# A change to a kernel

A Trainium2 kernel in raw Bass. Each change is traced through the code before it is run; then its result is given, and at the end why.

## The inputs

From the reference program:

~~~python
kernel_name = 'mk_decoder_preln_d1_seqx_r4_9d57a5'
~~~

The reference program's inputs, by name, type and shape:

~~~text
x: float32 [8, 256, 1024]
ctx_4096: float32 [8, 256, 1024]
L0_attn_Win: float32 [128, 1024]
L0_attn_bin: float32 [128]
L0_attn_ln1_w: float32 [4, 128]
L0_attn_ln1_b: float32 [4, 128]
L0_attn_phz_re: float32 [4, 128]
L0_attn_phz_im: float32 [4, 128]
L0_attn_lc_re: float32 [4, 128]
L0_attn_lc_im: float32 [4, 128]
L0_attn_sc_lin: float32 [4, 128]
L0_attn_ln2_w: float32 [4, 128]
L0_attn_ln2_b: float32 [4, 128]
L0_attn_W1: float32 [4, 512, 128]
L0_attn_b1: float32 [4, 512]
L0_attn_W2: float32 [4, 128, 512]
L0_attn_b2: float32 [4, 128]
L0_attn_lnl_w: float32 [128]
L0_attn_lnl_b: float32 [128]
L0_attn_Wout: float32 [1024, 128]
L0_attn_bout: float32 [1024]
L0_xattn_conv_w: float32 [1, 2, 7]
L0_xattn_bn_gamma: float32 [1]
L0_xattn_bn_beta: float32 [1]
L0_ffn_gate_w: float32 [1024, 8]
L0_ffn_expert_w: float32 [8, 1024, 1024]
~~~

## The kernel

This version passes the check below. Parts that the changes do not touch are left out, as marked.

~~~python
from contextlib import ExitStack
import concourse.bass as bass
from concourse import mybir
F32 = mybir.dt.float32
I32 = mybir.dt.int32
U32 = mybir.dt.uint32
BF16 = mybir.dt.bfloat16
ALU = mybir.AluOpType
ACT = mybir.ActivationFunctionType
AX = mybir.AxisListType
ds = bass.ds
P = 128
BANK = 512
EPS = 1e-5
FLT_MAX = 3.4028234663852886e38
# ... lines 16 to 19 left out
def decoder_kernel(nc, x, ctx_map, w_in, b_in, ln1_w, ln1_b, phz_re, phz_im, lc_re, lc_im, sc_lin, ln2_w, ln2_b,
                   w1, b1, w2, b2, lnl_w, lnl_b, w_out, b_out, conv_w, bn_gamma, bn_beta, gate_w, expert_w, out):
    B, S, D = x.shape
# ... lines 23 to 25 left out
    E = gate_w.shape[1]
    N = B * S
    NT = N // P
    KD = D // P
# ... lines 30 to 39 left out
    SLOTS = 2 * N // P + E - 1
    IN_FLIGHT = 3
    QP = 32
    QK = P // QP
    QD = D // QK
    NMISC = 3
    TAPS = conv_w.shape[2]
# ... lines 47 to 53 stand in the diff
            return ctx.enter_context(nc.sbuf_tensor(name, shape, dt))
        def sem(name):
            return ctx.enter_context(nc.semaphore(name))
        X = sb("X", [P, NT, D])
        Xf = X[:, :, :].rearrange("p t d -> p (t d)")
        T = sb("T", [P, KD, N])
        Tf = T[:, :, :].rearrange("p k n -> p (k n)")
        M = sb("M", [P, KD, N], mybir.dt.bfloat16)
        H = sb("H", [P, N])
        nat = sb("nat", [P, TPC, D])
        natf = nat[:, :, :].rearrange("p u d -> p (u d)")
        fin = sb("fin", [P, 2, CW])
# ... lines 66 to 72 stand in the diff
        pos_half = sb("pos_half", [P, NT])
        late = sb("late", [P, 2 * D])
        wout_t, bout_b = late[:, 0:D], late[:, D:2 * D]
        gate = sb("gate", [P, KD, E])
# ... lines 77 to 103 left out
        iota_lane = sb("iota_lane", [P, P])
        iota_slot = sb("iota_slot", [P, SLOTS])
        rev_e = sb("rev_e", [P, NT, E])
        step_t = sb("step_t", [P, E, NT])
        later_t = sb("later_t", [P, E * NT])
        tok1 = sb("tok1", [P, NT])
        spare = sb("spare", [P, 1])
        quarter = sb("quarter", [P, 1])
# ... lines 112 to 117 left out
        const_ready = sem("const_ready")
        set_pe = sem("set_pe")
# ... lines 120 to 126 stand in the diff
        io_step = io[:, 384:512].rearrange("p (e t) -> p e t", e=E)
        io_tok, io_spare, io_part = io[:, 512:528], io[:, 528:529], io[:, 529:530]
        held = sem("held")
        def hold(eng, done, n):
            eng.wait_ge(done, n)
            eng.sem_inc(held, 1)
# ... lines 133 to 138 left out
        def load_row(sp, t):
            if t >= RQ + EARLY:
                sp.wait_ge(x1_done, 2 * (t - RQ) + 2)
            sp.dma_start(X[:, t, :], x2d[t * P:(t + 1) * P, :]).then_inc(x_in[t % RQ], 16)
# ... lines 143 to 164 left out
        def ln_stats(dve, m, t):
# ... lines 166 to 168 left out
            v.bn_stats(st6[:, u, 6:12], X[:, t, BANK:D]).then_inc(ln_stat, 1)
# ... lines 170 to 285 left out
        with nc.Block() as block:
# ... lines 287 to 347 left out
            def _(pool):
# ... lines 349 to 386 left out
                def turn_out(v):
                    hold(pool, scanned, v + 1)
                    g.tensor_tensor(by_seq(b_buf, v), by_seq(b_buf, v), sin_t[:, v // CH:v // CH + 1, :].to_broadcast([P, BPC, S]), ALU.mult).then_inc(b_back, 1)
# ... lines 390 to 434 left out
                g.memset(ident[:, :], 0.0).then_inc(const_ready, 1)
                g.memset(ones[:, :], 1.0).then_inc(const_ready, 1)
                g.memset(ewide[:, :], 0.0).then_inc(const_ready, 1)
# ... lines 438 to 447 stand in the diff
                g.iota(io_lane, [[1, P]], base=0, channel_multiplier=0).then_inc(const_ready, 1)
                g.iota(io_slot, [[1, SLOTS]], base=0, channel_multiplier=0).then_inc(const_ready, 1)
                g.iota(io_rev, [[0, NT], [-1, E]], base=E, channel_multiplier=0).then_inc(const_ready, 1)
                g.iota(io_step, [[0, E], [P, NT]], base=0, channel_multiplier=0).then_inc(const_ready, 1)
                g.iota(io_tok, [[P, NT]], base=1, channel_multiplier=1).then_inc(const_ready, 1)
                g.iota(io_spare, [[0, 1]], base=N + 1, channel_multiplier=1).then_inc(const_ready, 1)
                g.iota(io_part, [[0, 1]], base=0, channel_multiplier=1).then_inc(const_ready, 1)
# ... lines 455 to 459 left out
                for dst, val in ((c_low, LOW), (c_width, HIGH - LOW), (c_one, 1.0), (c_aim, AIM_S), (c_inv, -1.0)):
                    ins = g.memset(dst, val)
                ins.then_inc(sel_pool, 1)
# ... lines 463 to 487 left out
            def _(pe):
# ... lines 489 to 540 left out
                def back(v, first, last):
                    if first == 0:
                        pe.wait_ge(w2_set, v // CH + 1)
                        if v >= 1:
                            pe.wait_ge(h_out, v)
                    for t in range(first, last):
                        pe.wait_ge(hid_act, v * FT + t + 1)
                        mm = nc.tensor.matmul(bank[OB][:, :], w2c[v // CH % 2][:, t, :], hid[:, v % 2, t, :], start=(t == 0), stop=(t == FT - 1))
                    if last == FT:
                        mm.then_inc(o_mm, 1)
                def fill(b, n):
# ... lines 552 to 599 left out
                def embed(q):
# ... lines 601 to 604 left out
                        embedded(t)
                    pe.wait_ge(e_rt, q + 1)
# ... lines 607 to 613 stand in the diff
                nc.tensor.matmul(bank[1][:, 0:NL], center[:, :], layer_par[:, :, B2], start=True, stop=True)
                nc.tensor.matmul(bank[1][:, NL:NL + 1], center[:, :], block_par[:, 0:1], start=True, stop=True).then_inc(set_pe, 1)
# ... lines 616 to 666 left out
            def _(act):
# ... lines 668 to 680 left out
                def copies(b, n):
# ... lines 682 to 684 left out
                    a.activation(tile_y(b, slice(2 * n, 2 * n + 2)), bank[TURN][:, :].rearrange("p (k s) -> p k s", k=2), ACT.Copy,
                                 scale=-1.0).then_inc(ctx_set, 1)
# ... lines 687 to 791 left out
            def _(dve):
# ... lines 793 to 906 left out
                n_link = [0]
                def link(ins):
                    n_link[0] += 1
                    ins.then_inc(set_dve, 1)
                    dve.wait_ge(set_dve, n_link[0])
                def x_stats(q):
                    for u in range(TPC):
# ... lines 914 to 916 left out
                        v_.bn_stats(st6[:, u, 6:12], x_row(t)[:, BANK:D]).then_inc(e_stat, 1)
# ... lines 918 to 928 left out
                def banded(ins):
                    n_band[0] += 1
                    ins.then_inc(tab_dve, 1)
                    dve.wait_ge(tab_dve, n_band[0])
                def taps(c):
                    if c == 0:
                        dve.wait_ge(ld_misc, NMISC * 16)
                    banded(v_.tensor_scalar(band[:, c, :], ewide[:, 0:3 * P], convw[:, c * TAPS:c * TAPS + 1], None, ALU.mult))
# ... lines 937 to 943 stand in the diff
                link(v_.tensor_copy(layer_par[:, :, B1:B1 + FT], bank[0][:, 40:56].rearrange("p (l t) -> p l t", l=NL)))
# ... lines 945 to 948 left out
                v_.bn_stats(st6[:, 0, 6:12], nat[:, 0, BANK:D]).then_inc(win_cent, 1)
# ... lines 950 to 952 left out
                v_.tensor_scalar(nat[:, 0, :], nat[:, 0, :], mv[:, 0, 0:1], None, ALU.subtract).then_inc(win_cent, 1)
# ... lines 954 to 1070 left out
            def _(sp):
                missed = sp.value_load(off_i[0:1, 0:1], min_val=0, max_val=P)
                with sp.If(missed > 0):
                    sp.sem_inc(all_tp, 1)
                    with sp.Fori(0, B) as b:
                        sp.wait_ge(all_tp, b + 1)
                        sp.dma_start(cin_all, ctx_map[ds(b, 1), :, :].rearrange("a (h p) l -> p (a h) l", p=P)).then_inc(all_in, 16)
            @block.tensor
            def _(pe):
                missed = pe.value_load(off_i[0:1, 0:1], min_val=0, max_val=P)
                with pe.If(missed > 0):
                    with pe.Fori(0, B) as b:
                        pe.wait_ge(all_in, b * 16 + 16)
                        pe.wait_ge(all_w, b * 5 + 1)
                        for k in range(KD):
                            for h in range(CT):
                                mm = nc.tensor.transpose(bank[k // 2][:, (k % 2) * S + h * P:(k % 2) * S + (h + 1) * P],
                                                         cin_all[:, h, k * P:(k + 1) * P], ident[:, :])
                        mm.then_inc(all_tp, 1)
# ... lines 1090 to 1115 left out
        KU = KD // 2
# ... lines 1117 to 1125 left out
        logits = sb("logits", [P, NT, E])
# ... lines 1127 to 1131 left out
        p1_mm = sem("p1_mm")
# ... lines 1133 to 1147 left out
        def in_late(*shape):
# ... lines 1149 to 1154 left out
            flat = late[:, lo - n:lo]
# ... lines 1156 to 1165 left out
        g_part = in_late(E)
        known = in_late(NT, E)
# ... lines 1168 to 1173 stand in the diff
        wslot = Tf.rearrange("p (w k n) -> p w k n", w=2, k=KD)
        out_init = sem("out_init")
        w_in_sem = [sem(f"w_in{w}") for w in range(2)]
        nrm_st = [sem(f"nrm_st{u}") for u in range(2)]
        gmul, gm_first, gm_done, back_mm, x2_done = (sem(n) for n in ("gmul", "gm_first", "gm_done", "back_mm", "x2_done"))
        l_mm, l_set, ln_nb, p1_cp, p1_tp, gs_mm = (sem(n) for n in ("l_mm", "l_set", "ln_nb", "p1_cp", "p1_tp", "gs_mm"))
        BACK, P1_BANK, P2_BANK = (0, 1, 6, 7), 2, 3
# ... lines 1181 to 1188 left out
        def wait_gated(eng, b, n):
            if b == 0:
                eng.wait_ge(gm_first, n + 1)
            else:
                eng.wait_ge(gm_done, 2 * (b - 1) + n + 1)
        with nc.Block() as block:
            @block.sync
            def _(sp):
                for t in range(EARLY, NT):
                    load_row(sp, t)
                for b in range(B):
                    for h in range(CT):
                        t = b * CT + h
# ... lines 1202 to 1209 stand in the diff
                    sp.dma_start(wslot[:, w, :, :], expert_src(w)).then_inc(w_in_sem[w], 16)
            @block.gpsimd
            def _(pool):
                for t in range(NT):
                    ln_pow(pool, 0, t)
                pool.wait_ge(g_dve, 7)
                nc.gpsimd.tensor_tensor(grs[:, :], gvar[:, :], neg_half[:, 0:2], ALU.pow).then_inc(g_pool, 1)
                for n in range(2):
                    gated_half(nc.gpsimd, 1, n, pool.wait_ge).then_inc(gm_done, 1)
                for b in range(B):
                    if b + 2 < B:
                        for n in range(2):
                            gated_half(nc.gpsimd, b + 2, n, pool.wait_ge).then_inc(gm_done, 1)
                    for h in range(CT):
                        ln_pow(pool, 1, b * CT + h)
            @block.tensor
            def _(pe):
# ... lines 1227 to 1259 left out
                nc.tensor.matmul(bank[1][:, 0:2], ones[:, :], gsum[:, :], start=True, stop=True).then_inc(g_pe, 1)
                pe.wait_ge(g_dve, 6)
                nc.tensor.matmul(bank[6][:, 0:2], ones[:, :], gsum[:, :], start=True, stop=True).then_inc(g_pe, 1)
                first_part(pe, 2, KU, KD)
                first_part(pe, 3, 0, KU)
                def back(b):
                    for n in range(2):
                        wait_gated(pe, b, n)
                        for h in range(CT):
                            if b > 0:
                                pe.wait_ge(x2_done, 4 * (b - 1) + 2 * n + h + 1)
                            for j in range(KU):
                                mm = nc.tensor.transpose(bank[BACK[2 * h + n]][:, j * P:(j + 1) * P], T[:, n * KU + j, b * S + h * P:b * S + (h + 1) * P], ident[:, :])
                            mm.then_inc(back_mm, 1)
                def first_turned(c):
                    pe.wait_ge(p1_cp, c + 1)
                    for u in range(GROUP // P):
                        t = c * (GROUP // P) + u
                        mm = nc.tensor.transpose(bank[P1_BANK][:, t * E:(t + 1) * E], by_expert[c % 2][:, u * P:(u + 1) * P], ident[0:E, 0:E])
                    mm.then_inc(p1_tp, 1)
# ... lines 1280 to 1285 stand in the diff
                            mm = nc.tensor.matmul(bank[P2_BANK][:, t * E:(t + 1) * E], T[:, k, t * P:(t + 1) * P], gate[:, k, :], start=(k == 0), stop=(k == KD - 1))
                    mm.then_inc(l_mm, 1)
                back(0)
                first_part(pe, 3, KU, KD)
# ... lines 1290 to 1302 stand in the diff
                def copies(b, first, last):
                    for k in range(first, last):
                        act.wait_ge(x1_tp, (CT * b + 1) * KU + k // 2 + 1)
                        a.activation(T[:, k, b * S:(b + 1) * S], bank[TB[k // 2]][:, (k % 2) * S:(k % 2 + 1) * S], ACT.Copy,
                                     accum_out=totals[:, k, b:b + 1]).then_inc(t_set, 1)
                def sums(n):
# ... lines 1309 to 1312 left out
                    for k in range(KU):
                        ins = a.activation(junk[k], crux[n % 2][:, k, :], ACT.Copy, accum_out=pooled[:, 1, 0, h * KU + k, b:b + 1])
                    ins.then_inc(cr_sum, 1)
# ... lines 1316 to 1328 left out
                def gates_of(b):
                    if b >= 2:
                        act.sem_inc(held, 1)
                        wait_gated(act, b - 2, 1)
                        act.sem_inc(held, 1)
                    else:
                        hold(act, g_dve, 11)
                    for k in range(KD):
                        ins = a.activation(gsel[b % 2][:, k, :], M[:, k, b * S:(b + 1) * S], ACT.Identity,
                                           scale=z[:, 0, k * B + b:k * B + b + 1], bias=z[:, 1, k * B + b:k * B + b + 1])
                        if k % KU == KU - 1:
                            ins.then_inc(gmul, 1)
                def normed(t):
# ... lines 1342 to 1345 left out
                    a.activation(by_quarter[h], X[:, t, :].rearrange("p (k i a) -> p k i a", i=QK, k=KD), ACT.Identity,
                                 scale=rstd_of(1, t), bias=back_of(1, t)).then_inc(ln_out, 1)
                gates_of(0)
                gates_of(1)
                for b in range(B):
                    if b + 2 < B:
                        gates_of(b + 2)
# ... lines 1353 to 1360 stand in the diff
                def crucial(n):
                    hold(dve, t_set, (n // CT) * KD + (n % CT + 1) * KU)
# ... lines 1363 to 1365 left out
                    for k in range(KU):
                        ins = v.tensor_tensor_reduce(crux[n % 2][:, k, :], unit(T, n)[:, k, :], unit(M, n)[:, k, :], 1.0, -FLT_MAX, ALU.mult, ALU.max,
                                                     pool_at(0, n)[:, k:k + 1])
                    ins.then_inc(cr_mul, 1)
                def maxima(n):
# ... lines 1371 to 1373 left out
                    for k in range(KU):
                        ins = v.tensor_tensor_reduce(rest[:, k, :], unit(T, n)[:, k, :], crux[n % 2][:, k, :], 1.0, -FLT_MAX, ALU.subtract, ALU.max,
                                                     pool_at(1, n)[:, k:k + 1])
                    ins.then_inc(re_max, 1)
                def normed(t):
# ... lines 1379 to 1381 left out
                    v.tensor_scalar(ring[t % 2], X[:, t, :], mean_of(0, t), rstd_of(0, t), ALU.subtract, ALU.mult).then_inc(ln_out, 1)
# ... lines 1383 to 1393 left out
                dve.wait_ge(t_set, KD * B)
                dve.wait_ge(cr_sum, UNITS)
                hold(dve, re_max, UNITS)
                v.tensor_tensor(avg[1], totals, avg[0], ALU.subtract).then_inc(av_set, 1)
# ... lines 1398 to 1401 left out
                n_link = [0]
                def link(ins):
                    n_link[0] += 1
                    ins.then_inc(g_dve, 1)
                    dve.wait_ge(g_dve, n_link[0])
# ... lines 1407 to 1425 left out
                def then(ins):
                    n_then[0] += 1
                    ins.then_inc(l_set, 1)
                    dve.wait_ge(l_set, n_then[0])
                def over_e(ap):
                    return ap.unsqueeze(2).to_broadcast([P, NT, E])
# ... lines 1432 to 1455 left out
                def behind(b):
                    for h in range(CT):
                        back_shift(CT * b + h)
                for b in range(B):
# ... lines 1460 to 1466 left out
                    if b == 2:
                        dve.wait_ge(gs_mm, 1)
                        then(v.tensor_copy(g_all, bank[P1_BANK][:, NT * E:NT * E + E]))
                        dve.wait_ge(p1_tp, 4)
                        then(v.tensor_tensor(std, ve_all(0), rs_all(0), ALU.mult))
# ... lines 1472 to 1633 stand in the diff
        xgt = [Xf[:, (3 + u) * D:(4 + u) * D].rearrange("p (k n) -> p k n", k=KD) for u in range(IN_FLIGHT)]
        xg_blocks = [xg[u].rearrange("p (c k a) -> p c k a", c=QK, k=KD) for u in range(IN_FLIGHT)]
        xgt_blocks = [xgt[u].rearrange("p k (c b) -> p c k b", c=QK) for u in range(IN_FLIGHT)]
# ... lines 1637 to 1639 left out
        col_s = [sb(f"col_s{u}", [P, QK], U32) for u in range(IN_FLIGHT)]
        col_d = [sb(f"col_d{u}", [P, 1], U32) for u in range(IN_FLIGHT)]
        col_p = [sb(f"col_p{u}", [P, 1]) for u in range(IN_FLIGHT)]
# ... lines 1643 to 1654 stand in the diff
                        sp.wait_ge(tile_mm, used)
                        sp.dma_start(wslot[:, w, :, :], expert_w[ds(i * 2 + w + 2, 1), :, :].rearrange("a (k p) n -> p (a k) n", p=P)).then_inc(w_in_sem[w], 16)
                    for w in range(2):
                        sp.wait_ge(w_in_sem[w], i * 16 + 32)
                        sp.sem_inc(w_ready, 1)
            @block.gpsimd
            def _(pool):
# ... lines 1662 to 1667 left out
                def scatter(j, u, first=False):
# ... lines 1669 to 1672 left out
                    pool.sem_inc(held, 1)
                    g.indirect_dma_start(out=out[:, :], out_offset=bass.IndirectOffsetOnAxis(ap=col_d[u][:, 0:1], axis=0),
# ... lines 1675 to 1681 stand in the diff
                    gather(IN_FLIGHT + u, u)
                    scatter(u, u, first=u == 0)
# ... lines 1684 to 1697 left out
            def _(pe):
                def products(i, u):
# ... lines 1700 to 1706 left out
                    for n in range(2):
                        for k in range(KD):
                            mm = nc.tensor.matmul(bank[2 * u + n][:, :], xgt[u][:, k, :],
# ... lines 1710 to 1715 stand in the diff
                used = pe.value_load(end_i[0:1, E - 1:E], min_val=1, max_val=SLOTS + 1)
# ... lines 1717 to 1720 left out
            def _(act):
                def first_half(j, u):
                    act.wait_ge(y_mm, j + 1)
                    act.wait_ge(cols_set, j + 1)
                    nc.scalar.activation(yv[u][:, 0:BANK], bank[2 * u][:, :], ACT.Copy, scale=col_p[u][:, 0:1]).then_inc(y_act, 1)
                act.sem_inc(y_act, IN_FLIGHT)
                with act.Fori(0, ITER) as i:
                    for u in range(IN_FLIGHT):
                        first_half(i * IN_FLIGHT + u, u)
                used = act.value_load(end_i[0:1, E - 1:E], min_val=1, max_val=SLOTS + 1)
                for u, j in enumerate(LAST):
                    with act.If(used > j + 1):
                        first_half(j, u)
            @block.vector
            def _(dve):
# ... lines 1736 to 1741 left out
                def sources(j, u):
                    if not isinstance(j, int) or j >= IN_FLIGHT:
                        dve.wait_ge(xg_tp, j - IN_FLIGHT + 1)
                    v.tensor_copy(col_s[u][:, :], src_i[:, ds(j, 1), :].rearrange("p a c -> p (a c)")).then_inc(src_set, 1)
                def columns(j, u):
                    v.tensor_copy(col_d[u][:, :], dst_i[:, ds(j, 1)])
                    v.tensor_copy(col_p[u][:, :], pair_p[:, ds(j, 1)]).then_inc(cols_set, 1)
                def second_half(j, u):
                    dve.wait_ge(cols_set, j + 1)
                    dve.wait_ge(tile_mm, j + 2)
                    v.tensor_scalar(yv[u][:, BANK:D], bank[2 * u + 1][:, :], col_p[u][:, 0:1], None, ALU.mult).then_inc(y_dve, 1)
# ... lines 1753 to 1758 stand in the diff
                    sources(u + IN_FLIGHT, u)
# ... lines 1760 to 1808 left out
~~~

## The check

Each version is built for the chip and then run in the instruction-level simulator with its race detector on. The run must end, and the outputs must be finite and agree with the reference within bounds. A version can fail by a data race, a semaphore race, a deadlock, NaN or inf, wrong values, a read of memory that it has not written, or a refusal by the build. The simulator fills memory that was never written with NaN and refuses most reads of bytes that still belong to an earlier tile.

## Change 1, to the kernel above

~~~diff
--- before.py
+++ after.py
@@ -47,7 +47,7 @@
     HALF = TAPS // 2
     assert DM == P and SLOTS % IN_FLIGHT == 0 and D == 2 * BANK
     x2d = x.rearrange("b s d -> (b s) d")
-    x_nrm = nc.dram_tensor("x_nrm", [N, D], F32, kind="Internal").ap()
+    x_nrm = nc.dram_tensor("x_nrm", [N + 1, D], F32, kind="Internal").ap()
     ctx = ExitStack()
     with ctx:
         def sb(name, shape, dt=F32):
@@ -66,7 +66,7 @@
         bank = [ctx.enter_context(nc.psum_tensor(f"bank{i}", [P, BANK], F32)) for i in range(8)]
         ident = sb("ident", [P, P])
         ones = sb("ones", [P, P])
-        utri = sb("utri", [P, P])
+        upto_neg = sb("upto_neg", [P, P])
         center = sb("center", [P, P])
         inv_col = sb("inv_col", [P, 1])
         neg_half = sb("neg_half", [P, NT])
@@ -120,7 +120,6 @@
         set_act = sem("set_act")
         set_dve = sem("set_dve")
         set_pool = sem("set_pool")
-        NCONST = 9
         io = Tf[:, 0:1024].bitcast(I32)
         io_lane, io_slot = io[:, 0:P], io[:, 128:128 + SLOTS]
         io_rev = io[:, 256:384].rearrange("p (t e) -> p t e", e=E)
@@ -438,10 +437,11 @@
                 g.memset(inv_col[:, :], 1.0 / P).then_inc(const_ready, 1)
                 g.memset(neg_half[:, :], -0.5).then_inc(const_ready, 1)
                 g.memset(pos_half[:, :], 0.5).then_inc(const_ready, 1)
-                pool.wait_ge(const_ready, 6)
+                g.memset(upto_neg[:, :], 0.0).then_inc(const_ready, 1)
+                pool.wait_ge(const_ready, 7)
                 g.affine_select(out=ident[:, :], in_=ident[:, :], compare_op=ALU.not_equal, fill=1.0, base=0,
                                 pattern=[[-1, P]], channel_multiplier=1).then_inc(const_ready, 1)
-                g.affine_select(out=utri[:, :], in_=ones[:, :], compare_op=ALU.is_gt, fill=0.0, base=0,
+                g.affine_select(out=upto_neg[:, :], in_=upto_neg[:, :], compare_op=ALU.is_gt, fill=-1.0, base=0,
                                 pattern=[[1, P]], channel_multiplier=-1).then_inc(const_ready, 1)
                 g.affine_select(out=ewide[:, :], in_=ewide[:, :], compare_op=ALU.not_equal, fill=1.0, base=-(P + HALF),
                                 pattern=[[1, 3 * P + TAPS - 1]], channel_multiplier=-1).then_inc(const_ready, 1)
@@ -607,7 +607,7 @@
                     if q > 0:
                         pe.wait_ge(e_bcs, q)
                     spread(q, ZB, e_bc)
-                pe.wait_ge(const_ready, 9)
+                pe.wait_ge(const_ready, 10)
                 pe.wait_ge(ld_rows, 14 * 16)
                 nc.tensor.transpose(bank[0][:, 0:59], rows_raw[0:59, :], ident[0:59, 0:59]).then_inc(set_pe, 1)
                 pe.wait_ge(set_dve, 4)
@@ -937,7 +937,7 @@
                     for j in range(1, TAPS):
                         w_ = convw[:, c * TAPS + j:c * TAPS + j + 1]
                         banded(v_.scalar_tensor_tensor(band[:, c, :], ewide[:, j:j + 3 * P], w_, band[:, c, :], ALU.mult, ALU.add))
-                dve.wait_ge(const_ready, 16)
+                dve.wait_ge(const_ready, 17)
                 link(v_.tensor_scalar(center[:, :], ident[:, :], -1.0 / P, None, ALU.add))
                 dve.wait_ge(set_pe, 1)
                 link(v_.tensor_copy(layer_par[:, :, 0:6], bank[0][:, 0:24].rearrange("p (k l) -> p l k", k=6)))
@@ -1168,6 +1168,70 @@
         shift = in_late(NT, E)
         g_dve, g_pe, g_pool, g_act = (sem(n) for n in ("g_dve", "g_pe", "g_pool", "g_act"))
         CNT = D * B
+        Mf = M[:, :, :].rearrange("p k n -> p (k n)").bitcast(F32)
+        xo = 0
+        def small(*shape, dt=F32):
+            nonlocal xo
+            n = 1
+            for s in shape:
+                n *= s
+            xo += n
+            assert xo <= KD * N // 2
+            flat = Mf[:, xo - n:xo]
+            names = "abc"[:len(shape)]
+            return (flat if dt == F32 else flat.bitcast(dt)).rearrange(f"p ({' '.join(names)}) -> p {' '.join(names)}", **dict(zip(names, shape)))
+        best = small(2, NT)
+        hot = small(2, NT, E)
+        eq = small(NT, E)
+        first = small(NT)
+        masked = small(NT, E)
+        either = small(E, NT)
+        e2 = small(NT)
+        prob = small(2, NT)
+        prefix = small(E, NT)
+        full = small(E, NT)
+        need = small(E)
+        ends = small(E + 1)
+        begin, end = ends[:, 0:E], ends[:, 1:E + 1]
+        place = small(NT, E)
+        pos_i = small(2, NT, dt=I32)
+        lane_i = small(2, NT, dt=I32)
+        slot_i = small(2, NT, dt=I32)
+        lane = small(2, NT)
+        past = small(E, SLOTS)
+        who = small(SLOTS)
+        who_i = small(SLOTS, dt=I32)
+        odd_i = small(SLOTS, dt=I32)
+        ready_i = small(SLOTS, dt=I32)
+        end_i = small(E, dt=I32)
+        WIDE = SLOTS + SLOTS % 2
+        def small16(*shape):
+            n = 1
+            for s in shape:
+                n *= s
+            flat = small(n // 2).bitcast(BF16)
+            names = "abc"[:len(shape)]
+            return flat.rearrange(f"p ({' '.join(names)}) -> p {' '.join(names)}", **dict(zip(names, shape)))
+        lane_row = small16(P)
+        tile_base = small16(NT, WIDE)
+        sel = small16(QK, QK * QP)
+        hot_lane = [natf[:, k * N:k * N + NT * P // 2].bitcast(BF16).rearrange("p (t l) -> p t l", t=NT) for k in range(2)]
+        at_slot = [small16(NT, WIDE) for _ in range(2)]
+        of_token = [small16(NT, 2, WIDE) for _ in range(2)]
+        of_prob = [small16(NT, 3, WIDE) for _ in range(2)]
+        piece = [small16(2, NT) for _ in range(3)]
+        prob_rest = [small(2, NT) for _ in range(2)]
+        tok_parts = small16(2, WIDE)
+        tok4 = small(SLOTS)
+        pair_p = small(SLOTS)
+        unused = small(SLOTS)
+        src_i = small(SLOTS, QK, dt=U32)
+        p_set, p_mm = sem("p_set"), sem("p_mm")
+        PLACE, TOTAL, TOKEN, SOURCE, PROB = 5, 4, 0, 1, 6
+        r_sel = sem("r_sel")
+        dst_i = small(SLOTS, dt=U32)
+        dst_f = small(SLOTS)
+        r_dve, r_act, r_pe, hot_set, tok_set = (sem(n) for n in ("r_dve", "r_act", "r_pe", "hot_set", "tok_set"))
         gsel = [natf[:, u * N:(u + 1) * N].rearrange("p (k s) -> p k s", k=KD) for u in range(2)]
         nring = [H[:, u * D:(u + 1) * D] for u in range(2)]
         by_quarter = [nring[u].rearrange("p (i k a) -> p k i a", i=QK, k=KD) for u in range(2)]
@@ -1202,8 +1266,9 @@
                         sp.wait_ge(x2_done, 4 * b + 2 + h + 1)
                         sp.dma_start(out[t * P:(t + 1) * P, :], X[:, t, :]).then_inc(out_init, 16)
                         sp.wait_ge(ln_out, NT + t + 1)
-                        sp.dma_start(x_nrm[t * P:(t + 1) * P, :], nring[h]).then_inc(nrm_st[h], 16)
+                        sp.dma_start(x_nrm[1 + t * P:1 + (t + 1) * P, :], nring[h]).then_inc(nrm_st[h], 16)
                 sp.dma_start(out[N:N + P, :], X[:, 0, :]).then_inc(out_init, 16)
+                sp.dma_start(x_nrm[0:1, :], nring[0][0:1, :]).then_inc(out_init, 16)
                 sp.wait_ge(back_mm, 4 * B)
                 sp.wait_ge(l_mm, B)
                 for w in range(2):
@@ -1280,6 +1345,8 @@
                 def second_part(b):
                     if b == 0:
                         pe.wait_ge(p1_cp, 2)
+                    for n in range(2):
+                        wait_gated(pe, b, n)
                     for h in range(CT):
                         t = CT * b + h
                         for k in range(KD):
@@ -1290,13 +1357,32 @@
                 first_turned(0)
                 first_turned(1)
                 nc.tensor.matmul(bank[P1_BANK][:, NT * E:NT * E + E], ones[:, :], g_part, start=True, stop=True).then_inc(gs_mm, 1)
-                for b in range(B):
-                    if b + 1 < B:
-                        back(b + 1)
-                    if b == 0:
-                        first_turned(2)
-                        first_turned(3)
+                back(1)
+                first_turned(2)
+                first_turned(3)
+                second_part(0)
+                second_part(1)
+                for b in range(2, B):
                     second_part(b)
+                    back(b)
+                def flat(ap):
+                    return ap.rearrange("p a b -> p (a b)")
+                pe.wait_ge(r_dve, 14)
+                nc.tensor.matmul(bank[TOTAL][:, 0:E], ones[:, :], prefix[:, :, NT - 1], start=True, stop=True).then_inc(r_pe, 1)
+                nc.tensor.matmul(bank[PLACE][:, 0:NT * E], upto_neg[:, :], flat(either), start=True, stop=False)
+                nc.tensor.matmul(bank[PLACE][:, 0:NT * E], ones[:, :], flat(prefix), start=False, stop=True).then_inc(r_pe, 1)
+                for k in range(2):
+                    pe.wait_ge(hot_set, k + 1)
+                    for t in range(NT):
+                        mm = nc.tensor.matmul(bank[TOKEN][:, 0:2 * WIDE], hot_lane[k][:, t, :], of_token[k][:, t, :, :].rearrange("p a s -> p (a s)"),
+                                              start=(k == 0 and t == 0), stop=(k == 1 and t == NT - 1))
+                mm.then_inc(r_pe, 1)
+                pe.wait_ge(r_sel, QK)
+                pe.wait_ge(tok_set, 1)
+                for c in range(QK):
+                    for j in range(2):
+                        mm = nc.tensor.matmul(bank[SOURCE][:, c * SLOTS:(c + 1) * SLOTS], sel[:, c, :], tok_parts[:, j, 0:SLOTS], start=(j == 0), stop=(j == 1))
+                mm.then_inc(r_pe, 1)
             @block.scalar
             def _(act):
                 a = nc.scalar
@@ -1353,8 +1439,14 @@
                     if b > 0:
                         for h in range(CT):
                             normed((b - 1) * CT + h)
+                for k in range(QK):
+                    a.copy(sel[:, k, :].rearrange("p (i b) -> p i b", i=QK), ident[:, k * QP:(k + 1) * QP].unsqueeze(1).to_broadcast([P, QK, QP])).then_inc(r_sel, 1)
+                a.copy(lane_row, iota_lane[:, :]).then_inc(r_sel, 1)
+                a.activation(tile_base, step_t[:, 0, :].unsqueeze(2).to_broadcast([P, NT, WIDE]), ACT.Copy, scale=float(QK)).then_inc(r_sel, 1)
                 for h in range(CT):
                     normed((B - 1) * CT + h)
+                act.wait_ge(r_dve, 13)
+                a.activation(e2[:, :], e2[:, :], ACT.Exp).then_inc(r_act, 1)
             @block.vector
             def _(dve):
                 v = nc.vector
@@ -1472,162 +1564,61 @@
                         then(v.tensor_tensor(known, bank[P1_BANK][:, 0:NT * E].rearrange("p (t e) -> p t e", e=E), over_e(std), ALU.mult))
                         then(v.tensor_tensor(shift, over_e(mean_all(0)), over_t(g_all), ALU.mult))
                         then(v.tensor_tensor(known, known, shift, ALU.add))
-                behind(B - 1)
+                dve.wait_ge(l_mm, B)
+                then(v.tensor_tensor(known, known, bank[P2_BANK][:, 0:NT * E].rearrange("p (t e) -> p t e", e=E), ALU.add))
                 then(v.tensor_tensor(shift, over_e(mean_all(1)), over_t(g_all), ALU.mult))
                 then(v.tensor_tensor(known, known, shift, ALU.subtract))
-                dve.wait_ge(l_mm, B)
-                then(v.tensor_tensor(known, known, bank[P2_BANK][:, 0:NT * E].rearrange("p (t e) -> p t e", e=E), ALU.add))
+                behind(B - 1)
                 then(v.tensor_tensor(logits[:, :, :], known, over_e(rs_all(1)), ALU.mult))
-        Mf = M[:, :, :].rearrange("p k n -> p (k n)").bitcast(F32)
-        xo = 0
-        def small(*shape, dt=F32):
-            nonlocal xo
-            n = 1
-            for s in shape:
-                n *= s
-            xo += n
-            assert xo <= KD * N // 2
-            flat = Mf[:, xo - n:xo]
-            names = "abc"[:len(shape)]
-            return (flat if dt == F32 else flat.bitcast(dt)).rearrange(f"p ({' '.join(names)}) -> p {' '.join(names)}", **dict(zip(names, shape)))
-        best = small(2, NT)
-        hot = small(2, NT, E)
-        eq = small(NT, E)
-        first = small(NT)
-        masked = small(NT, E)
-        either = small(NT, E)
-        e2 = small(NT)
-        prob = small(2, NT)
-        tot = small(E, NT)
-        upto = small(E, NT)
-        full = small(E, NT)
-        need = small(E)
-        end = small(E)
-        begin = small(E)
-        place = small(NT, E)
-        pos = small(2, NT)
-        pos_i = small(2, NT, dt=I32)
-        lane_i = small(2, NT, dt=I32)
-        lane = small(2, NT)
-        slot = small(2, NT)
-        past = small(E, SLOTS)
-        who = small(SLOTS)
-        who_i = small(SLOTS, dt=I32)
-        odd_i = small(SLOTS, dt=I32)
-        ready_i = small(SLOTS, dt=I32)
-        end_i = small(E, dt=I32)
-        hot_lane = natf[:, 0:2 * NT * P].rearrange("p (k t l) -> p k t l", k=2, t=NT)
-        hot_slot = [small(NT, 2, SLOTS) for _ in range(2)]
-        at_slot = small(NT, SLOTS)
-        tokp1 = small(SLOTS)
-        pair_p = small(SLOTS)
-        unused = small(SLOTS)
-        tok_f = small(SLOTS)
-        src_i = small(SLOTS, QK, dt=U32)
-        sel = small(QK, QK, QP)
-        r_sel = sem("r_sel")
-        dst_i = small(SLOTS, dt=U32)
-        dst_f = small(SLOTS)
-        r_dve, r_act, r_pe, hot_set, tok_set = (sem(n) for n in ("r_dve", "r_act", "r_pe", "hot_set", "tok_set"))
-        with nc.Block() as block:
-            @block.scalar
-            def _(act):
-                for k in range(QK):
-                    nc.scalar.copy(sel[:, :, k, :], ident[:, :].rearrange("p (g b) -> p g b", g=QK)).then_inc(r_sel, 1)
-                act.wait_ge(r_dve, 13)
-                nc.scalar.activation(e2[:, :], e2[:, :], ACT.Exp).then_inc(r_act, 1)
-            @block.tensor
-            def _(pe):
-                pe.wait_ge(r_dve, 12)
-                nc.tensor.matmul(bank[0][:, 0:NT * E], utri[:, :], either[:, :, :].rearrange("p t e -> p (t e)"), start=True, stop=True)
-                nc.tensor.matmul(bank[1][:, 0:NT * E], ones[:, :], either[:, :, :].rearrange("p t e -> p (t e)"), start=True, stop=True).then_inc(r_pe, 1)
+                n_route = [0]
+                def route(ins):
+                    n_route[0] += 1
+                    ins.then_inc(r_dve, 1)
+                    dve.wait_ge(r_dve, n_route[0])
+                route(v.tensor_reduce(best[:, 0, :], logits[:, :, :], AX.X, ALU.max))
+                route(v.tensor_tensor(eq[:, :, :], logits[:, :, :], over_e(best[:, 0, :]), ALU.is_equal))
+                route(v.tensor_tensor(eq[:, :, :], eq[:, :, :], rev_e[:, :, :], ALU.mult))
+                route(v.tensor_reduce(first[:, :], eq[:, :, :], AX.X, ALU.max))
+                route(v.tensor_tensor(hot[:, 0, :, :], eq[:, :, :], over_e(first[:, :]), ALU.is_equal))
+                route(v.scalar_tensor_tensor(masked[:, :, :], hot[:, 0, :, :], -FLT_MAX, logits[:, :, :], ALU.mult, ALU.add))
+                route(v.tensor_reduce(best[:, 1, :], masked[:, :, :], AX.X, ALU.max))
+                route(v.tensor_tensor(eq[:, :, :], masked[:, :, :], over_e(best[:, 1, :]), ALU.is_equal))
+                route(v.tensor_tensor(eq[:, :, :], eq[:, :, :], rev_e[:, :, :], ALU.mult))
+                route(v.tensor_reduce(first[:, :], eq[:, :, :], AX.X, ALU.max))
+                route(v.tensor_tensor(hot[:, 1, :, :], eq[:, :, :], over_e(first[:, :]), ALU.is_equal))
+                v.tensor_tensor(e2[:, :], best[:, 1, :], best[:, 0, :], ALU.subtract)
+                route(v.tensor_tensor(either.rearrange("p e t -> p t e"), hot[:, 0, :, :], hot[:, 1, :, :], ALU.add))
+                v.memset(begin[:, 0:1], 0.0).then_inc(r_dve, 1)
+                n_route[0] += 1
+                route(v.tensor_tensor_scan(prefix.rearrange("p e t -> p (e t)"), later_t[:, :], either.rearrange("p e t -> p (e t)"), 0.0, ALU.mult, ALU.add))
+                assert n_route[0] == 14
+                dve.wait_ge(r_pe, 1)
+                route(v.tensor_tensor(full[:, :, :], step_t[:, :, :], bank[TOTAL][:, 0:E].unsqueeze(2).to_broadcast([P, E, NT]), ALU.is_lt))
+                route(v.tensor_reduce(need[:, :], full[:, :, :], AX.X, ALU.add))
+                route(v.tensor_tensor_scan(end, ones[:, 0:E], need[:, :], 0.0, ALU.mult, ALU.add))
+                dve.wait_ge(r_pe, 2)
+                route(v.scalar_tensor_tensor(place[:, :, :], begin.unsqueeze(1).to_broadcast([P, NT, E]), float(P),
+                                             bank[PLACE][:, 0:NT * E].rearrange("p (e t) -> p t e", e=E), ALU.mult, ALU.add))
+                route(v.tensor_tensor(hot[:, :, :, :], hot[:, :, :, :], place[:, :, :].unsqueeze(1).to_broadcast([P, 2, NT, E]), ALU.mult))
+                with nc.allow_low_precision(reason="whole numbers under 2^13"):
+                    route(v.tensor_reduce(pos_i[:, :, :], hot[:, :, :, :], AX.X, ALU.add))
+                v.tensor_scalar(lane_i[:, :, :], pos_i[:, :, :], P - 1, None, ALU.bitwise_and)
+                route(v.tensor_scalar(slot_i[:, :, :], pos_i[:, :, :], 7, None, ALU.logical_shift_right))
+                dve.wait_ge(r_sel, QK + 2)
+                v.tensor_copy(lane[:, :, :], lane_i[:, :, :])
                 for k in range(2):
-                    pe.wait_ge(hot_set, k + 1)
+                    route(v.tensor_tensor(at_slot[k][:, :, 0:SLOTS], iota_slot[:, :].unsqueeze(1).to_broadcast([P, NT, SLOTS]),
+                                          slot_i[:, k, :].unsqueeze(2).to_broadcast([P, NT, SLOTS]), ALU.is_equal))
+                    v.tensor_scalar(of_token[k][:, :, 0, 0:SLOTS], at_slot[k][:, :, 0:SLOTS], tok1[:, 0:1], float(QK), ALU.mult, ALU.mult)
+                    v.tensor_tensor(of_token[k][:, :, 1, 0:SLOTS], at_slot[k][:, :, 0:SLOTS], tile_base[:, :, 0:SLOTS], ALU.mult)
                     for t in range(NT):
-                        mm = nc.tensor.matmul(bank[2][:, 0:2 * SLOTS], hot_lane[:, k, t, :], hot_slot[k][:, t, :, :].rearrange("p a s -> p (a s)"),
-                                              start=(k == 0 and t == 0), stop=(k == 1 and t == NT - 1))
-                mm.then_inc(r_pe, 1)
-                pe.wait_ge(r_sel, QK)
-                pe.wait_ge(tok_set, 1)
-                for c in range(QK):
-                    mm = nc.tensor.matmul(bank[3][:, c * SLOTS:(c + 1) * SLOTS], sel[:, c, :, :].rearrange("p i b -> p (i b)"), tok_f[:, :],
-                                          start=True, stop=True)
-                mm.then_inc(r_pe, 1)
-            @block.vector
-            def _(dve):
-                v = nc.vector
-                n_link = [0]
-                def link(ins):
-                    n_link[0] += 1
-                    ins.then_inc(r_dve, 1)
-                    dve.wait_ge(r_dve, n_link[0])
-                def over_e(ap):
-                    return ap.unsqueeze(2).to_broadcast([P, NT, E])
-                link(v.tensor_reduce(best[:, 0, :], logits[:, :, :], AX.X, ALU.max))
-                link(v.tensor_tensor(eq[:, :, :], logits[:, :, :], over_e(best[:, 0, :]), ALU.is_equal))
-                link(v.tensor_tensor(eq[:, :, :], eq[:, :, :], rev_e[:, :, :], ALU.mult))
-                link(v.tensor_reduce(first[:, :], eq[:, :, :], AX.X, ALU.max))
-                link(v.tensor_tensor(hot[:, 0, :, :], eq[:, :, :], over_e(first[:, :]), ALU.is_equal))
-                link(v.scalar_tensor_tensor(masked[:, :, :], hot[:, 0, :, :], -FLT_MAX, logits[:, :, :], ALU.mult, ALU.add))
-                link(v.tensor_reduce(best[:, 1, :], masked[:, :, :], AX.X, ALU.max))
-                link(v.tensor_tensor(eq[:, :, :], masked[:, :, :], over_e(best[:, 1, :]), ALU.is_equal))
-                link(v.tensor_tensor(eq[:, :, :], eq[:, :, :], rev_e[:, :, :], ALU.mult))
-                link(v.tensor_reduce(first[:, :], eq[:, :, :], AX.X, ALU.max))
-                link(v.tensor_tensor(hot[:, 1, :, :], eq[:, :, :], over_e(first[:, :]), ALU.is_equal))
-                link(v.tensor_tensor(either[:, :, :], hot[:, 0, :, :], hot[:, 1, :, :], ALU.add))
-                assert n_link[0] == 12
-                link(v.tensor_tensor(e2[:, :], best[:, 1, :], best[:, 0, :], ALU.subtract))
-                dve.wait_ge(r_act, 1)
-                link(v.tensor_scalar(prob[:, 0, :], e2[:, :], 1.0, None, ALU.add))
-                link(v.reciprocal(prob[:, 0, :], prob[:, 0, :]))
-                link(v.tensor_tensor(prob[:, 1, :], e2[:, :], prob[:, 0, :], ALU.mult))
-                dve.wait_ge(r_pe, 1)
-                link(v.tensor_copy(tot[:, :, :], bank[1][:, 0:NT * E].rearrange("p (t e) -> p e t", e=E)))
-                link(v.tensor_tensor_scan(upto[:, :, :].rearrange("p e t -> p (e t)"), later_t[:, :], tot[:, :, :].rearrange("p e t -> p (e t)"),
-                                          0.0, ALU.mult, ALU.add))
-                link(v.tensor_tensor(full[:, :, :], step_t[:, :, :], upto[:, :, NT - 1:NT].to_broadcast([P, E, NT]), ALU.is_lt))
-                link(v.tensor_reduce(need[:, :], full[:, :, :], AX.X, ALU.add))
-                link(v.tensor_tensor_scan(end[:, :], ones[:, 0:E], need[:, :], 0.0, ALU.mult, ALU.add))
-                link(v.tensor_tensor(begin[:, :], end[:, :], need[:, :], ALU.subtract))
-                link(v.tensor_tensor(upto[:, :, :], upto[:, :, :], tot[:, :, :], ALU.subtract))
-                link(v.scalar_tensor_tensor(upto[:, :, :], begin[:, :].unsqueeze(2).to_broadcast([P, E, NT]), float(P), upto[:, :, :], ALU.mult, ALU.add))
-                link(v.tensor_tensor(place[:, :, :], bank[0][:, 0:NT * E].rearrange("p (t e) -> p t e", e=E),
-                                     upto[:, :, :].rearrange("p e t -> p t e"), ALU.add))
-                for k in range(2):
-                    link(v.tensor_tensor(eq[:, :, :], hot[:, k, :, :], place[:, :, :], ALU.mult))
-                    link(v.tensor_reduce(pos[:, k, :], eq[:, :, :], AX.X, ALU.add))
-                link(v.tensor_copy(pos_i[:, :, :], pos[:, :, :]))
-                link(v.tensor_scalar(lane_i[:, :, :], pos_i[:, :, :], P - 1, None, ALU.bitwise_and))
-                link(v.tensor_copy(lane[:, :, :], lane_i[:, :, :]))
-                link(v.tensor_scalar(pos_i[:, :, :], pos_i[:, :, :], 7, None, ALU.logical_shift_right))
-                link(v.tensor_copy(slot[:, :, :], pos_i[:, :, :]))
-                link(v.tensor_tensor(past[:, :, :], iota_slot[:, :].unsqueeze(1).to_broadcast([P, E, SLOTS]),
-                                     end[:, :].unsqueeze(2).to_broadcast([P, E, SLOTS]), ALU.is_ge))
-                link(v.tensor_reduce(who[:, :], past[:, :, :].rearrange("p e s -> p s e"), AX.X, ALU.add))
-                link(v.tensor_scalar(who[:, :], who[:, :], float(E - 1), None, ALU.min))
-                link(v.tensor_copy(who_i[:, :], who[:, :]))
-                link(v.tensor_scalar(odd_i[:, :], who_i[:, :], 1, None, ALU.bitwise_and))
-                link(v.tensor_scalar(ready_i[:, :], who[:, :], 1.0, None, ALU.add))
-                link(v.tensor_scalar(end_i[:, :], end[:, :], 1.0, None, ALU.add))
-                for k in range(2):
-                    v.tensor_tensor(hot_lane[:, k, :, :], iota_lane[:, :].unsqueeze(1).to_broadcast([P, NT, P]),
-                                    lane[:, k, :].unsqueeze(2).to_broadcast([P, NT, P]), ALU.is_equal)
-                    link(v.tensor_tensor(at_slot[:, :, :], iota_slot[:, :].unsqueeze(1).to_broadcast([P, NT, SLOTS]),
-                                         slot[:, k, :].unsqueeze(2).to_broadcast([P, NT, SLOTS]), ALU.is_equal))
-                    v.tensor_tensor(hot_slot[k][:, :, 0, :], at_slot[:, :, :], tok1[:, :].unsqueeze(2).to_broadcast([P, NT, SLOTS]), ALU.mult)
-                    link(v.tensor_tensor(hot_slot[k][:, :, 1, :], at_slot[:, :, :], prob[:, k, :].unsqueeze(2).to_broadcast([P, NT, SLOTS]), ALU.mult))
-                    dve.sem_inc(hot_set, 1)
-                dve.wait_ge(r_pe, 2)
-                link(v.tensor_copy(tokp1[:, :], bank[2][:, 0:SLOTS]))
-                link(v.tensor_copy(pair_p[:, :], bank[2][:, SLOTS:2 * SLOTS]))
-                link(v.tensor_scalar(unused[:, :], tokp1[:, :], 0.0, spare[:, 0:1], ALU.is_equal, ALU.mult))
-                link(v.tensor_scalar(tok_f[:, :], tokp1[:, :], -1.0, 0.0, ALU.add, ALU.max))
-                dve.sem_inc(tok_set, 1)
-                link(v.tensor_tensor(dst_f[:, :], tokp1[:, :], unused[:, :], ALU.add))
-                link(v.tensor_scalar(dst_i[:, :], dst_f[:, :], -1.0, None, ALU.add))
+                        ins = v.tensor_scalar(hot_lane[k][:, t, :], lane_row, lane[:, k, t:t + 1], None, ALU.is_equal)
+                    ins.then_inc(hot_set, 1)
                 dve.wait_ge(r_pe, 3)
-                link(v.tensor_scalar(src_i[:, :, :].rearrange("p s c -> p c s"), bank[3][:, 0:QK * SLOTS].rearrange("p (c s) -> p c s", c=QK),
-                                     float(QK), quarter[:, 0:1], ALU.mult, ALU.add))
+                v.tensor_copy(tok_parts[:, :, 0:SLOTS], bank[TOKEN][:, 0:2 * WIDE].rearrange("p (j s) -> p j s", j=2)[:, :, 0:SLOTS]).then_inc(tok_set, 1)
+                dve.wait_ge(r_pe, 4)
+                route(v.tensor_scalar(src_i[:, :, :].rearrange("p s c -> p c s"), bank[SOURCE][:, 0:QK * SLOTS].rearrange("p (c s) -> p c s", c=QK),
+                                      quarter[:, 0:1], None, ALU.add))
         ITER = SLOTS // IN_FLIGHT - 1
         LAST = range(ITER * IN_FLIGHT, SLOTS)
         xg = [Xf[:, u * D:(u + 1) * D] for u in range(IN_FLIGHT)]
@@ -1643,12 +1634,14 @@
         xg_in = [sem(f"xg_in{u}") for u in range(IN_FLIGHT)]
         src_set, cols_set, xg_tp, y_mm, y_act, y_dve, y_out, w_ready, tile_mm = (sem(n) for n in (
             "src_set", "cols_set", "xg_tp", "y_mm", "y_act", "y_dve", "y_out", "w_ready", "tile_mm"))
+        r_fin = sem("r_fin")
         with nc.Block() as block:
             @block.sync
             def _(sp):
                 for w in range(2):
                     sp.wait_ge(w_in_sem[w], 16)
                     sp.sem_inc(w_ready, 1)
+                sp.wait_ge(cols_set, IN_FLIGHT)
                 with sp.Fori(0, E // 2 - 1) as i:
                     for w in range(2):
                         used = sp.value_load(end_i[0:1, ds(i * 2 + w, 1)], min_val=1, max_val=SLOTS + 1)
@@ -1675,7 +1668,7 @@
                                          in_=yv[u], in_offset=None, compute_op=ALU.add).then_inc(y_out, 16)
                 for u in range(2):
                     pool.wait_ge(nrm_st[u], B * 16)
-                pool.wait_ge(out_init, NT * 16 + 16)
+                pool.wait_ge(out_init, NT * 16 + 32)
                 for u in range(IN_FLIGHT):
                     gather(u, u)
                 for u in range(IN_FLIGHT):
@@ -1710,6 +1703,12 @@
                                                   Tf[:, ds(odd * (KD * D) + (k * D + n * BANK), BANK)], start=(k == 0), stop=(k == KD - 1))
                         mm.then_inc(y_mm if n == 0 else tile_mm, 1)
                 pe.sem_inc(tile_mm, 1)
+                for k in range(2):
+                    pe.wait_ge(p_set, k + 1)
+                    for t in range(NT):
+                        mm = nc.tensor.matmul(bank[PROB][:, 0:3 * WIDE], hot_lane[k][:, t, :], of_prob[k][:, t, :, :].rearrange("p a s -> p (a s)"),
+                                              start=(k == 0 and t == 0), stop=(k == 1 and t == NT - 1))
+                mm.then_inc(p_mm, 1)
                 with pe.Fori(0, ITER) as i:
                     for u in range(IN_FLIGHT):
                         products(i, u)
@@ -1753,6 +1752,40 @@
                 dve.sem_inc(y_dve, IN_FLIGHT)
                 for u in range(IN_FLIGHT):
                     sources(u, u)
+                n_weigh = [0]
+                def weigh(ins):
+                    n_weigh[0] += 1
+                    ins.then_inc(r_fin, 1)
+                    dve.wait_ge(r_fin, n_weigh[0])
+                v.tensor_scalar(end_i[:, :], end, 1.0, None, ALU.add)
+                dve.wait_ge(r_act, 1)
+                weigh(v.tensor_scalar(prob[:, 0, :], e2[:, :], 1.0, None, ALU.add))
+                weigh(v.reciprocal(prob[:, 0, :], prob[:, 0, :]))
+                weigh(v.tensor_tensor(prob[:, 1, :], e2[:, :], prob[:, 0, :], ALU.mult))
+                weigh(v.tensor_copy(piece[0], prob[:, :, :]))
+                weigh(v.tensor_tensor(prob_rest[0], prob[:, :, :], piece[0], ALU.subtract))
+                weigh(v.tensor_copy(piece[1], prob_rest[0]))
+                weigh(v.tensor_tensor(prob_rest[1], prob_rest[0], piece[1], ALU.subtract))
+                weigh(v.tensor_copy(piece[2], prob_rest[1]))
+                weigh(v.tensor_tensor(past[:, :, :], iota_slot[:, :].unsqueeze(1).to_broadcast([P, E, SLOTS]),
+                                      end.unsqueeze(2).to_broadcast([P, E, SLOTS]), ALU.is_ge))
+                weigh(v.tensor_reduce(who[:, :], past[:, :, :].rearrange("p e s -> p s e"), AX.X, ALU.add))
+                weigh(v.tensor_scalar(who[:, :], who[:, :], float(E - 1), None, ALU.min))
+                v.tensor_scalar(ready_i[:, :], who[:, :], 1.0, None, ALU.add)
+                weigh(v.tensor_copy(who_i[:, :], who[:, :]))
+                weigh(v.tensor_scalar(odd_i[:, :], who_i[:, :], 1, None, ALU.bitwise_and))
+                for k in range(2):
+                    for j in range(3):
+                        ins = v.tensor_tensor(of_prob[k][:, :, j, 0:SLOTS], at_slot[k][:, :, 0:SLOTS], piece[j][:, k, :].unsqueeze(2).to_broadcast([P, NT, SLOTS]), ALU.mult)
+                    ins.then_inc(p_set, 1)
+                token = bank[TOKEN][:, 0:2 * WIDE].rearrange("p (j s) -> p j s", j=2)
+                weigh(v.tensor_reduce(tok4[:, :], token[:, :, 0:SLOTS].rearrange("p j s -> p s j"), AX.X, ALU.add))
+                weigh(v.tensor_scalar(unused[:, :], tok4[:, :], 0.0, spare[:, 0:1], ALU.is_equal, ALU.mult))
+                weigh(v.scalar_tensor_tensor(dst_f[:, :], tok4[:, :], 1.0 / QK, unused[:, :], ALU.mult, ALU.add))
+                v.tensor_scalar(dst_i[:, :], dst_f[:, :], -1.0, None, ALU.add)
+                dve.wait_ge(p_mm, 1)
+                weigh(v.tensor_reduce(pair_p[:, :], bank[PROB][:, 0:3 * WIDE].rearrange("p (j s) -> p j s", j=3)[:, :, 0:SLOTS].rearrange("p j s -> p s j"), AX.X, ALU.add))
+                for u in range(IN_FLIGHT):
                     columns(u, u)
                 for u in range(LEAD):
                     turned(u, 0, u)
~~~

### Trace

1. The hunks in order.
- `x_nrm` grows to `N + 1` rows.
- `utri` becomes `upto_neg`, `NCONST` goes, one memset is added, and the `const_ready` waits 6, 9, 16 become 7, 10, 17.
- The `small` buffers move ahead of the gating block; `small16` bf16 views, `ends`, banks PLACE 5, TOTAL 4, TOKEN 0, SOURCE 1, PROB 6 and semaphores `p_set`, `p_mm` are added.
- SP stores shift by one row, with one extra DMA on `out_init`.
- PE reorders `second_part`/`back` and takes over the routing matmuls.
- ACT writes `sel`, `lane_row`, `tile_base`, `e2`.
- DVE reorders the logits tail and runs the routing chain; the routing block disappears.
- SP waits for `cols_set`, Pool for `NT * 16 + 32`, PE runs the PROB matmuls, and DVE does the weights and destinations under `r_fin`.

2. Constants. Memsets are ident, ones, ewide, inv_col, neg_half, pos_half, upto_neg = 7; three selects make 10; seven iotas make 17. All three new counts match. Waits in left-out lines are not visible.

3. Does `upto_neg` give the same place? The select expression is j - p: for j > p the 0 stays, otherwise -1. PLACE is minus the sum over p >= j of `either`, plus the all-lane sum of the inclusive `prefix`. That is everything in earlier tiles plus this tile's lanes below j, which is the old exclusive count. `start=True, stop=False` then `start=False, stop=True` cover the same 128 columns, so the second adds. TOTAL reads `prefix[:, :, NT - 1]`, the per-lane sum per expert. Values agree.

4. Space. With N=2048, D=1024, E=8, NT=16, SLOTS=39, WIDE=40, `small` holds 8192 words. Through `end_i` the sum is 1741; lane_row, tile_base, sel reach 2381; at_slot 3021; of_token 4301; of_prob 6221; the rest ends at 6724. The assert holds. `hot_lane` uses natf words 0:1024 and 2048:3072, inside the old 0:4096.

5. Do the routing buffers overwrite live M? The printed reader of M in the gating block's late part is ACT's `gates_of`. PE now does `wait_gated(pe, b, n)` before each `second_part(b)`, so `l_mm` = 8 implies every gated half is done, hence every `gates_of` finished. DVE waits `dve.wait_ge(l_mm, B)` long before its first `route`. Its `hot_lane` write over `gsel` is covered by the same chain. ACT writes `sel`, `lane_row` and `tile_base` behind `normed(13)`, whose wait on `ln_nb` follows Pool's gated half of b = 7 and so its own last `gates_of(7)`; DVE's `crucial` reads of M precede `g_dve` 11, for which ACT held. `gated_half`'s body is left out; the printed pattern is that `gsel` feeds it.

6. Can the PE order deadlock? It runs back(0), back(1), second(0), second(1), then second(b), back(b). For b=3, `gm_done` 5 and 6 come from Pool after `ln_pow` of b=0, which needs DVE statistics for b=0, reachable from back(0) and at most back(1). For b=7, `ln_pow` of b=4 is needed; back(4) through back(6) precede second(7). ACT's `gates_of(7)` comes after `normed` of b=3 and waits for gated b=5. No visible edge points forward. DVE's final `l_mm` = 8 needs second(7), which precedes back(7). It closes.

7. Logits tail. P2_BANK is read after `l_mm` 8. `mean_all(1)` is now read before `behind(B - 1)`. The intervening `then(known ...)` increments and is waited on after the loop's DVE work, so any preceding DVE mean write has completed. `rs_all(1)` is still read after `behind(B - 1)`. The loop body is partly left out.

8. Semaphore counts. Eleven routes, `either` = 12, memset `begin` = 13, scan = 14; the assert and PE's wait agree. ACT's wait of 13 fires on the memset, which follows the `e2` subtract on the FIFO. `r_pe` runs 1 TOTAL, 2 PLACE, 3 TOKEN, 4 SOURCE, and DVE waits in that order. `r_sel` reaches 4 + 2 = 6 = `QK + 2`.

9. PSUM. TOKEN and SOURCE reuse banks 0 and 1 of BACK. PE writes them after `hot_set`, behind DVE's whole x2 loop. Banks 4 and 5 are written after `r_dve` 14. Each bank is read only after its `r_pe` count. In SOURCE each c group finishes before the next `start`, so clearing the bank's bits hurts nothing: the Trainium skill's PSUM page says bits are cleared, not data.

10. Is an unwritten column read? `of_token[k][:, t, :, :]` and `of_prob` include column 39, which no new instruction writes. Those bytes lie in M, which `gates_of` reads for every k and b, so they hold earlier finite bf16 data. Each product column stands alone, and readers take `0:SLOTS`. No NaN and no effect on used columns.

11. bf16 precision. Part 0 is 4(p+1) <= 512, part 1 is 512t; both have at most 8 significant bits. Lanes 0..127 are exact. Probabilities are split into three bf16 pieces with fp32 remainders, about 24 bits. `tok_parts` copies only the 0:SLOTS columns and SOURCE reads only those.

12. Sources. The sum is 4(tok+1)+quarter, matching rows shifted by `1 + t * P`. An empty slot gives row 0, filled from `nring[0][0:1, :]`, whose last `ln_out` SP has already awaited. Pool's count is 16 row stores + tail + row zero = 18 times 16 = `NT * 16 + 32`. The gather body is left out. Destination: tok4/4 + unused - 1 gives tok, or N + p when empty, as before.

13. Same-engine chains in routing. `lane` is copied without its own increment, but the following `at_slot` route waits before the scalar read. `lane_i` is covered by the `slot_i` route. `at_slot` is waited on before `of_token`. No DVE instruction has two PSUM tensor inputs. Engine outputs into PSUM are absent. The integer reduce is inside `allow_low_precision`.

14. Last block: does `products` overwrite bank 0 before `tok4` reads it? u=0 writes banks 0 and 1. `xgt` needs DVE's `turned`, whose first call comes after `columns`, after the waited `tok4` reduce. The wait inside `products` is left out, but `sources` shows `xg_tp` as the signal that a tile was turned. Bank 6 is outside 2u+n, at most 5, so PROB is not overwritten.

15. Do engines load `odd_i`, `ready_i` or `end_i` too early? PE waits `p_set` 2; DVE writes all three before those increments. SP waits `cols_set` 3 before `value_load(end_i ...)`. ACT's load follows `cols_set` waits. DVE waits `p_mm`, which needs only `p_set`, already given. SP's new wait needs DVE and, through `p_mm`, PE's PROB matmuls, and neither waits for SP before that, so no cycle forms.

16. `hot_lane` is read by PROB ahead of any product on the in-order PE.

17. Weighing: no printed line leads to a failure. The riskiest new access is the routing data placed in M inside the gating block, closed by the new `wait_gated` in `second_part` and `dve.wait_ge(l_mm, B)`. Next is bank 0 reused by `products`, closed by `turned` following the `tok4` read. Remaining doubt sits in left-out gather bounds and constant waits. The forecast is a pass.

Verdict before the run: it passes the check (chance of passing: 77 in 100).

### Result

The version passed the check.

## Why change 1 passed

A near version failed with a data race:

~~~text
RaceCondition: Single-core race (core 0)
READ(T) without proper synchronization with prior op WRITE(T) which is Pool instruction #443, but this READ is only synchronized with Pool instructions through #442.
Prior Instruction I-5514 :  PL TensorTensor wait:S[p1_mm]>=2 out=[dt.float32@T_set+512:[[16384, 128], [2048, 4], [1, 256]]] in=[dt.float32@T_set+512:[[16384, 128], [2048, 4], [1, 256]], dt.float32@nat_set:[[4096, 128], [1, 1024]]] op=AluOpType.mult  update:S[gm_done]++1
[cut]
~~~

From that version to this one:

~~~diff
--- before.py
+++ after.py
@@ -1346,4 +1346,6 @@
                     if b == 0:
                         pe.wait_ge(p1_cp, 2)
+                    for n in range(2):
+                        wait_gated(pe, b, n)
                     for h in range(CT):
                         t = CT * b + h
~~~

The change most easily breaks where PE now runs `second_part(b)` before `back(b)` for b from 2. Its matmul reads `T[:, k, t * P:(t + 1) * P]`, which Pool multiplies in place through `gated_half`. In the kernel before the change, `back(b + 1)` preceded `second_part(b + 1)`, and the `wait_gated` inside `back` ordered both. In the new order that wait would come after the read; the added `wait_gated(pe, b, n)` for both n comes before it.

The near version lacked only those two lines. Its message names a Pool multiply writing T at offset 512 with 4 rows of stride 2048 and 256 columns: with S = 256 that is b = 2, n = 0, Pool instruction #443. PE was ordered only through #442, likely the second half of b = 1, which `back(1)` awaits. The cut message does not name the reader; likely it is a matmul of `second_part(2)`.

The deciding rule comes from the code and the message: for b from 1, `gm_done` must reach `2 * (b - 1) + n + 1` before `second_part(b)` or `back(b)` reads half n of T of b. The architecture page agrees that engines run in parallel and synchronize only through semaphores. The same wait makes `l_mm` = 8 follow every gated half, so routing data can enter M.

On a chip. No chip run of this version is shown, and a pass in the simulator leaves that open.

The trace in hindsight. The forecast was right. Step 5 decided it, with the correct lines, but only for M and `gsel`; step 6 quotes the new PE order and tests it only for deadlock. Neither says that `second_part` reads T while Pool may still be writing it, which is what the near run shows. Recounted: `small` ends at 6724 of 8192 words, `out_init` at 18 * 16 = 288, `gm_done` 5 and 6 for b = 3. Steps 5, 6, 12 and 14 lean partly on left-out bodies. The pass settles, for the simulator, the doubts about gather bounds and unseen constant waits.

To carry over. When a reader moves ahead of a sibling call on the same engine, list every wait that sibling performed and check that the reader has its own for each buffer written in place by another engine, here T by Pool.
